# A change to a kernel

A Trainium2 kernel in Tile for eight cores. Each change is traced through the code before it is run; then its result is given, and at the end why.

## The kernel

This version passes the check below.

~~~python
from concourse import mybir
import concourse.bass as bass
from concourse.masks import make_identity
from concourse.libnrt import (
    PhysicalAddress,
    get_dma_mask_from_physical,
    logical_to_physical_core_id,
)
BF = mybir.dt.bfloat16
F32 = mybir.dt.float32
ALU = mybir.AluOpType
ACTF = mybir.ActivationFunctionType
ENG = mybir.EngineType
EPS = 1e-5
CADD = 0.25
BSC = 1.0 / (128 * CADD)
NB = 16
CH = 4
NCH = NB // CH
T = CH * 128
def input_shard_spec():
    ax = ("core_a", "core_b", "hbm")
    return {"x": (ax, None, None), "adj": (ax, None, None)}
def kernel(tc, ins, outs):
    nc = tc.nc
    x, adj, out = ins["x"][:, :, :], ins["adj"][:, :, :], outs[0][:, :, :]
    from contextlib import ExitStack
    with ExitStack() as st:
        const = st.enter_context(tc.sbuf_pool(name="const", bufs=1))
        work = st.enter_context(tc.sbuf_pool(name="work", bufs=2))
        hpool = st.enter_context(tc.sbuf_pool(name="hp", bufs=3))
        pph = st.enter_context(tc.psum_pool(name="pph", bufs=2))
        ppo = st.enter_context(tc.psum_pool(name="ppo", bufs=1))
        pm = st.enter_context(tc.psum_pool(name="pm", bufs=3))
        xin = const.tile([128, NB, 128], BF, name="xin")
        adjn = const.tile([128, NB, 128], BF, name="adjn")
        wr = const.tile([128, 256], BF, name="wr")
        gb = const.tile([128, 2], BF, name="gb")
        brow = const.tile([1, 128], BF, name="brow")
        w1raw = const.tile([128, 8, 256], BF, name="w1raw")
        b1row = const.tile([1, 2048], BF, name="b1row")
        w2 = const.tile([128, 8, 256], BF, name="w2")
        wg = const.tile([128, 8], BF, name="wg")
        bgrow = const.tile([1, 8], BF, name="bgrow")
        b2x = const.tile([32, CH, 128], BF, name="b2x")
        xr = x.rearrange("b n d -> n b d")
        ar = adj.rearrange("b n d -> n b d")
        def ldx(c):
            nc.sync.dma_start(out=xin[:, c * CH:(c + 1) * CH], in_=xr[:, c * CH:(c + 1) * CH])
        def lda(c):
            nc.sync.dma_start(out=adjn[:, c * CH:(c + 1) * CH], in_=ar[:, c * CH:(c + 1) * CH])
        ldx(0)
        nc.scalar.dma_start(out=wr[:, 0:128], in_=ins["L0_gnn_W_rel"][:, :])
        nc.scalar.dma_start(out=wr[:, 128:256], in_=ins["L0_gnn_W_root"][:, :])
        nc.gpsimd.dma_start(out=gb[:, 0:1], in_=ins["L0_gnn_ln_gamma"][:].unsqueeze(1))
        nc.gpsimd.dma_start(out=gb[:, 1:2], in_=ins["L0_gnn_ln_beta"][:].unsqueeze(1))
        nc.scalar.dma_start(out=brow[:], in_=ins["L0_gnn_b_rel"][:].unsqueeze(0))
        lda(0)
        nc.sync.dma_start(out=w1raw[:], in_=ins["L0_ffn_W1"][:, :, :].rearrange("e d h -> d e h"))
        nc.scalar.dma_start(out=b1row[:], in_=ins["L0_ffn_b1"][:, :].rearrange("e h -> (e h)").unsqueeze(0))
        nc.scalar.dma_start(out=wg[:], in_=ins["L0_ffn_Wg"][:, :])
        nc.scalar.dma_start(out=bgrow[:], in_=ins["L0_ffn_bg"][:].unsqueeze(0))
        ldx(1)
        lda(1)
        nc.sync.dma_start(out=w2[:], in_=ins["L0_ffn_W2"][:, :, :].rearrange("e (p two) d -> p e (two d)", two=2))
        for c in range(2, NCH):
            ldx(c)
            lda(c)
        ident = const.tile([128, 128], BF, name="ident")
        make_identity(nc, ident[:])
        cen = const.tile([128, 128], BF, name="cen")
        nc.vector.tensor_scalar(cen[:], ident[:], -1.0 / 128, None, op0=ALU.add)
        bsc = const.tile([1, 128], BF, name="bsc")
        nc.vector.memset(bsc[:], BSC)
        mhalf = const.tile([128, 8], F32, name="mhalf")
        nc.vector.memset(mhalf[:], -0.5)
        nc.vector.memset(b2x[:], 0.0)
        for j in range(CH):
            nc.gpsimd.dma_start(out=b2x[j * 8:(j + 1) * 8, j, :], in_=ins["L0_ffn_b2"][:, :])
        gbf = const.tile([128, 2], F32, name="gbf")
        nc.vector.tensor_copy(gbf[:], gb[:])
        wrg = const.tile([128, 256], BF, name="wrg")
        nc.vector.tensor_scalar(wrg[:], wr[:], gbf[:, 0:1], None, op0=ALU.mult)
        ones = const.tile([128, 128], BF, name="ones")
        nc.vector.memset(ones[:], BSC)
        bbc = const.tile([128, 128], BF, name="bbc")
        nc.vector.tensor_scalar(bbc[:], ones[:], gbf[:, 1:2], None, op0=ALU.mult)
        wc = const.tile([128, 256], BF, name="wc")
        p = pm.tile([128, 512], F32, name="pm")
        nc.tensor.matmul(p[:, 0:256], lhsT=cen[:], rhs=wrg[:], start=True, stop=False)
        nc.tensor.matmul(p[:, 0:256], lhsT=bbc[:], rhs=wr[:], start=False, stop=False)
        nc.tensor.matmul(p[:, 128:256], lhsT=bsc[:], rhs=brow[:], start=False, stop=True)
        nc.scalar.copy(wc[:], p[:, 0:256])
        wgh = const.tile([128, 8], BF, name="wgh")
        wgl = const.tile([128, 8], BF, name="wgl")
        p = pm.tile([128, 512], F32, name="pm")
        nc.tensor.matmul(p[:, 0:8], lhsT=cen[:], rhs=wg[:], start=True, stop=False)
        nc.tensor.matmul(p[:, 0:8], lhsT=bsc[:], rhs=bgrow[:], start=False, stop=True)
        nc.vector.tensor_copy(wgh[:], p[:, 0:8])
        nc.vector.tensor_tensor(wgl[:], p[:, 0:8], wgh[:], op=ALU.subtract)
        w1c = const.tile([128, 8, 256], BF, name="w1c")
        def prep_w1():
            for q in range(4):
                p = pm.tile([128, 512], F32, name="pm")
                nc.tensor.matmul(p[:], lhsT=cen[:], rhs=w1raw[:, 2 * q:2 * q + 2, :], start=True, stop=False)
                nc.tensor.matmul(p[:], lhsT=bsc[:], rhs=b1row[:, q * 512:(q + 1) * 512], start=False, stop=True)
                nc.scalar.copy(w1c[:, 2 * q:2 * q + 2, :], p[:])
        adjT = const.tile([128, NB, 128], BF, name="adjT")
        def prep_adj(c):
            p = pm.tile([128, CH, 128], BF, name="pm")
            for j in range(CH):
                nc.tensor.transpose(p[:, j], adjn[:, c * CH + j], ident[:])
            nc.scalar.copy(adjT[:, c * CH:(c + 1) * CH], p[:])
        x1 = const.tile([128, NB, 128], F32, name="x1")
        outsb = const.tile([128, NB, 128], BF, name="outsb")
        big = const.tile([128, NCH, 8, T], BF, name="big")
        def stats(src):
            s6 = work.tile([128, CH, 6], F32, name="s6")
            mv = work.tile([128, CH, 2], F32, name="mv")
            for j in range(CH):
                nc.vector.bn_stats(s6[:, j], src[:, j])
            for j in range(CH):
                nc.vector.bn_aggr(mv[:, j], s6[:, j])
            return mv
        def gnn(c):
            xs = xin[:, c * CH:(c + 1) * CH]
            mv = stats(xs)
            vv = work.tile([128, 2, CH], F32, name="vv")
            nc.vector.tensor_scalar(vv[:, 0], mv[:, :, 1], 1.0 + EPS, EPS * EPS, op0=ALU.mult, op1=ALU.add)
            nc.vector.tensor_scalar(vv[:, 1], mv[:, :, 1], EPS, None, op0=ALU.add)
            sc = work.tile([128, 2, CH], F32, name="sc")
            nc.gpsimd.tensor_tensor(sc[:], vv[:], mhalf[:].rearrange("p (a b) -> p a b", a=2), op=ALU.pow)
            sb = work.tile([128, 2, CH], F32, name="sb")
            nc.vector.scalar_tensor_tensor(sb[:, 0], mv[:, :, 0], -1.0, sc[:, 0], op0=ALU.mult, op1=ALU.mult)
            nc.vector.scalar_tensor_tensor(sb[:, 1], mv[:, :, 0], -1.0, sc[:, 1], op0=ALU.mult, op1=ALU.mult)
            nc.vector.tensor_scalar(sb[:, 0], sb[:, 0], CADD, None, op0=ALU.add)
            s1p = work.tile([128, CH], F32, name="s1p")
            nc.vector.tensor_scalar(s1p[:], sc[:, 1], 1.0, None, op0=ALU.add)
            xh = work.tile([128, CH, 128], BF, name="xh")
            for j in range(CH):
                nc.vector.tensor_scalar(xh[:, j], xs[:, j], sc[:, 0, j:j + 1], sb[:, 0, j:j + 1], op0=ALU.mult, op1=ALU.add)
            res = work.tile([128, CH, 128], F32, name="res")
            for j in range(CH):
                nc.gpsimd.tensor_scalar(res[:, j], xs[:, j], s1p[:, j:j + 1], sb[:, 1, j:j + 1], op0=ALU.mult, op1=ALU.add)
            pt = pm.tile([128, CH, 128], BF, name="pm")
            for j in range(CH):
                nc.tensor.transpose(pt[:, j], xh[:, j], ident[:])
            xhT = work.tile([128, CH, 128], BF, name="xhT")
            nc.vector.tensor_copy(xhT[:], pt[:])
            pa = pm.tile([128, CH, 128], F32, name="pm")
            for j in range(CH):
                nc.tensor.matmul(pa[:, j], lhsT=xhT[:, j], rhs=wc[:, 0:128], start=True, stop=True)
            hw = work.tile([128, CH, 128], BF, name="hw")
            nc.vector.tensor_copy(hw[:], pa[:])
            pb = pm.tile([128, CH, 128], F32, name="pm")
            for j in range(CH):
                nc.tensor.matmul(pb[:, j], lhsT=xhT[:, j], rhs=wc[:, 128:256], start=True, stop=False)
                nc.tensor.matmul(pb[:, j], lhsT=adjT[:, c * CH + j], rhs=hw[:, j], start=False, stop=True)
            xc = x1[:, c * CH:(c + 1) * CH]
            nc.vector.scalar_tensor_tensor(xc, pb[:], 0.0, res[:], op0=ALU.max, op1=ALU.add)
        def route(c):
            xc = x1[:, c * CH:(c + 1) * CH]
            mv = stats(xc)
            ve = work.tile([128, CH], F32, name="ve")
            nc.vector.tensor_scalar(ve[:], mv[:, :, 1], EPS, None, op0=ALU.add)
            rs = work.tile([128, CH], F32, name="rs")
            nc.gpsimd.tensor_tensor(rs[:], ve[:], mhalf[:, 0:CH], op=ALU.pow)
            rb = work.tile([128, CH], F32, name="rb")
            nc.vector.scalar_tensor_tensor(rb[:], mv[:, :, 0], -1.0, rs[:], op0=ALU.mult, op1=ALU.mult)
            nc.vector.tensor_scalar(rb[:], rb[:], CADD, None, op0=ALU.add)
            xf = work.tile([128, CH, 128], BF, name="xf")
            for j in range(CH):
                nc.vector.tensor_scalar(xf[:, j], xc[:, j], rs[:, j:j + 1], rb[:, j:j + 1], op0=ALU.mult, op1=ALU.add)
            pt = pm.tile([128, CH, 128], BF, name="pm")
            for j in range(CH):
                nc.tensor.transpose(pt[:, j], xf[:, j], ident[:])
            xT = work.tile([128, CH, 128], BF, name="xT")
            nc.vector.tensor_copy(xT[:], pt[:])
            pg = pm.tile([128, CH, 8], F32, name="pm")
            for j in range(CH):
                nc.tensor.matmul(pg[:, j], lhsT=xT[:, j], rhs=wgh[:], start=True, stop=False)
                nc.tensor.matmul(pg[:, j], lhsT=xT[:, j], rhs=wgl[:], start=False, stop=True)
            sg = work.tile([128, CH, 8], F32, name="sg")
            nc.vector.tensor_copy(sg[:], pg[:])
            t8 = work.tile([128, CH, 8], F32, name="t8")
            for j in range(CH):
                nc.vector.max(t8[:, j], sg[:, j])
            m = work.tile([128, CH, 8], BF, name="m")
            nc.vector.tensor_tensor(m[:], sg[:], t8[:, :, 1:2].to_broadcast([128, CH, 8]), op=ALU.is_ge)
            pmt = pm.tile([32, 128], BF, name="pm")
            nc.tensor.transpose(pmt[:], m[:].rearrange("p j e -> p (j e)"), ident[:])
            mT = work.tile([32, 128], BF, name="mT")
            nc.vector.tensor_copy(mT[:], pmt[:])
            row = work.tile([1, CH, 8, 128], BF, name="row")
            nc.sync.dma_start(out=row[:].rearrange("o j e t -> o (j e) t"), in_=mT[:])
            mbc = work.tile([128, CH, 8, 128], BF, name="mbc")
            nc.gpsimd.partition_broadcast(mbc[:].rearrange("p j e t -> p (j e t)"), row[:].rearrange("p j e t -> p (j e t)"), channels=128)
            xe = work.tile([128, 8, CH, 128], BF, name="xe")
            for e in range(8):
                nc.vector.tensor_tensor(xe[:, e], xT[:], mbc[:, :, e, :], op=ALU.mult)
            return xe, mT
        def ffn(c, xe, mT):
            po = ppo.tile([128, CH, 128], F32, name="po")
            for j in range(CH):
                nc.tensor.matmul(po[:, j], lhsT=mT[:], rhs=b2x[:, j], start=(j == 0), stop=False)
            for e in range(8):
                ph = pph.tile([128, 2, T], F32, name="ph")
                for k in range(2):
                    nc.tensor.matmul(ph[:, k], lhsT=w1c[:, e, k::2], rhs=xe[:, e], start=True, stop=True)
                h = hpool.tile([128, 2, T], BF, name="h")
                nc.scalar.activation(h[:], ph[:], ACTF.Gelu)
                for k in range(2):
                    for j in range(CH):
                        nc.tensor.matmul(
                            po[:, j], lhsT=h[:, k, j * 128:(j + 1) * 128], rhs=w2[:, e, k * 128:(k + 1) * 128],
                            start=False, stop=(e == 7 and k == 1 and j == CH - 1),
                        )
            nc.vector.tensor_tensor(outsb[:, c * CH:(c + 1) * CH], po[:], x1[:, c * CH:(c + 1) * CH], op=ALU.add)
        orr = out.rearrange("(r c j) n d -> c n r j d", r=8, c=NCH)
        def send(cc, c):
            for arm in tc.SwitchCoreId([ENG.Pool, ENG.SP], n=256):
                r = arm.logical % 8
                pd = logical_to_physical_core_id(arm.logical - r, arm.node_id_4 & 1, trn_type="TRN2")
                mine = outsb[:, c * CH:(c + 1) * CH]
                if r == 0:
                    if c == 0:
                        cc.wait_entry_barrier(synchronizes=[big[:]])
                    nc.sync.dma_start(out=orr[c, :, 0], in_=mine)
                    cc.wait_inc(cc.sems[c], 3 * 16 + 4 * 8, acquire=[big[:, c, 1:8]])
                    for j in range(CH):
                        nc.sync.dma_start(out=orr[c, :, 1:8, j], in_=big[:, c, 1:8, j * 128:(j + 1) * 128])
                else:
                    to = PhysicalAddress.from_phys(pd)
                    cc.remote_dma(
                        big[:, c, r], mine.rearrange("p j d -> p (j d)"), remote_sem=cc.sems[c], pid=to.pnc, routing_id=to.rid,
                        dma_engine_mask=get_dma_mask_from_physical(arm.pa.phys, pd),
                    )
        with tc.collective(replica_groups=[list(range(8))], shared_outs=[big[:]], sems=NCH) as cc:
            prep_adj(0)
            gnn(0)
            prep_w1()
            xm = {0: route(0)}
            prep_adj(1)
            gnn(1)
            xm[1] = route(1)
            for c in range(NCH):
                if c + 2 < NCH:
                    prep_adj(c + 2)
                    gnn(c + 2)
                ffn(c, *xm[c])
                if c + 2 < NCH:
                    xm[c + 2] = route(c + 2)
                send(cc, c)
~~~

## The check

Each version is built for the chip and then run in the instruction-level simulator with its race detector on. The run must end, and the outputs must be finite and agree with the reference within bounds. A version can fail by a data race, a semaphore race, a deadlock, NaN or inf, wrong values, a read of memory that it has not written, or a refusal by the build. The simulator fills memory that was never written with NaN and refuses most reads of bytes that still belong to an earlier tile. Tile gives a tile its slot at its first write; tiles of one tag take their slots in the order in which the code first writes them, while other ready work may be reordered; a deadlock over slots is found when the kernel is built. The race detector takes semaphore waits and drains, with what follows from them, as order. Queue order serves between TensorE's matmuls and transposes, except in the row-tile case below; on another engine it does not order a compute instruction's write after an earlier compute instruction's read, whatever the distance. It also counts as data races, when nothing orders them, two engines on one PSUM bank and 32-partition quadrant, reads included; two matmuls from different row tiles of one tiling mode into one bank and quadrant; and two Pool instructions in which different Q7 cores both read or both write the same 16 partitions, the cores being counted from each operand's start partition. A wait on an engine's compute instruction covers its earlier compute instructions. Most reads of SBUF or PSUM bytes last written under another tensor's name are refused, padding included.

## Change 1, to the kernel above

~~~diff
--- before.py
+++ after.py
@@ -15,9 +15,95 @@
 CADD = 0.25
 BSC = 1.0 / (128 * CADD)
 NB = 16
-CH = 4
-NCH = NB // CH
-T = CH * 128
+SZ = [2, 4, 4, 4, 2]
+PE_MASK = (0,)
+OFF = [sum(SZ[:i]) for i in range(len(SZ))]
+NCH = len(SZ)
+LAT = 150
+class Sched:
+    def __init__(self, slots):
+        self.tasks, self.order, self.soft = {}, [], []
+        self.slots = dict(slots)
+    def at(self, name, time):
+        self.tasks[name] = dict(name=name, opts={}, deps=[], done=time, eng=None, fn=None, alloc=None, free=None, lat=0)
+    def add(self, name, opts, fn, deps=(), alloc=None, free=None, lat=0, also=()):
+        for d in deps:
+            assert d in self.tasks, (name, d)
+        self.tasks[name] = dict(name=name, opts=opts, fn=fn, deps=list(deps), alloc=alloc, free=free, lat=lat, done=None, eng=None, also=also)
+        self.order.append(name)
+    def link(self, a, b, w):
+        self.soft.append((a, b, w))
+    def run(self):
+        T = self.tasks
+        succ = {n: [] for n in T}
+        for n in self.order:
+            for d in T[n]["deps"]:
+                succ[d].append((n, None))
+        for a, b, w in self.soft:
+            succ[a].append((b, w))
+        rank = {}
+        def rk(n):
+            if n not in rank:
+                t = T[n]
+                c = min(t["opts"].values()) if t["opts"] else 0
+                r = c + t["lat"]
+                for m, w in succ[n]:
+                    r = max(r, (c + t["lat"] + LAT if w is None else w) + rk(m))
+                rank[n] = r
+            return rank[n]
+        for n in reversed(self.order):
+            rk(n)
+        free = {}
+        for n in self.order:
+            for e in T[n]["opts"]:
+                free[e] = 0
+        slots = {k: [0] * v for k, v in self.slots.items()}
+        left = list(self.order)
+        out = []
+        while left:
+            ready = {}
+            for n in left:
+                t = T[n]
+                if any(T[d]["done"] is None for d in t["deps"]):
+                    continue
+                if t["alloc"] and not slots[t["alloc"]]:
+                    continue
+                ready[n] = t
+            best = None
+            for e in free:
+                pick = None
+                for n, t in ready.items():
+                    if e not in t["opts"]:
+                        continue
+                    r = max([0] + [T[d]["done"] + (LAT if T[d]["eng"] not in (None, e) else 0) for d in t["deps"]])
+                    if t["alloc"]:
+                        r = max(r, min(slots[t["alloc"]]) + LAT)
+                    st = max(r, free[e])
+                    for e2 in t["also"]:
+                        st = max(st, free[e2])
+                    if len(t["opts"]) > 1 and any(max(r, free[o]) + co < st + t["opts"][e] for o, co in t["opts"].items() if o != e):
+                        continue
+                    key = (max(0, st - free[e] - 60), -rank[n])
+                    if pick is None or key < pick[0]:
+                        pick = (key, st, n)
+                if pick and (best is None or pick[1] < best[0]):
+                    best = (pick[1], pick[2], e)
+            assert best, "no task can start"
+            st, n, e = best
+            t = T[n]
+            if t["alloc"]:
+                slots[t["alloc"]].remove(min(slots[t["alloc"]]))
+            end = st + t["opts"][e]
+            free[e] = end
+            for e2, c2 in t["also"].items() if t["also"] else ():
+                free[e2] = st + c2
+            t["done"], t["eng"] = end + t["lat"], e
+            if t["free"]:
+                slots[t["free"]].append(end)
+            left.remove(n)
+            out.append((st, e, n))
+            t["fn"](e) if len(t["opts"]) > 1 else t["fn"]()
+        return out
 def input_shard_spec():
     ax = ("core_a", "core_b", "hbm")
     return {"x": (ax, None, None), "adj": (ax, None, None)}
@@ -26,228 +112,334 @@
     x, adj, out = ins["x"][:, :, :], ins["adj"][:, :, :], outs[0][:, :, :]
     from contextlib import ExitStack
     with ExitStack() as st:
+        st.enter_context(tc.manual_schedule(engines={ENG.PE, ENG.Activation, ENG.DVE, ENG.Pool, ENG.SP}))
         const = st.enter_context(tc.sbuf_pool(name="const", bufs=1))
-        work = st.enter_context(tc.sbuf_pool(name="work", bufs=2))
-        hpool = st.enter_context(tc.sbuf_pool(name="hp", bufs=3))
+        work = st.enter_context(tc.sbuf_pool(name="work", bufs=5))
+        xpool = st.enter_context(tc.sbuf_pool(name="xp", bufs=3))
+        hpool = st.enter_context(tc.sbuf_pool(name="hp", bufs=4))
         pph = st.enter_context(tc.psum_pool(name="pph", bufs=2))
         ppo = st.enter_context(tc.psum_pool(name="ppo", bufs=1))
         pm = st.enter_context(tc.psum_pool(name="pm", bufs=3))
         xin = const.tile([128, NB, 128], BF, name="xin")
         adjn = const.tile([128, NB, 128], BF, name="adjn")
         wr = const.tile([128, 256], BF, name="wr")
-        gb = const.tile([128, 2], BF, name="gb")
-        brow = const.tile([1, 128], BF, name="brow")
+        rows = const.tile([1, 3, 128], BF, name="rows")
         w1raw = const.tile([128, 8, 256], BF, name="w1raw")
         b1row = const.tile([1, 2048], BF, name="b1row")
         w2 = const.tile([128, 8, 256], BF, name="w2")
         wg = const.tile([128, 8], BF, name="wg")
         bgrow = const.tile([1, 8], BF, name="bgrow")
-        b2x = const.tile([32, CH, 128], BF, name="b2x")
+        b2 = const.tile([8, 128], BF, name="b2")
         xr = x.rearrange("b n d -> n b d")
         ar = adj.rearrange("b n d -> n b d")
-        def ldx(c):
-            nc.sync.dma_start(out=xin[:, c * CH:(c + 1) * CH], in_=xr[:, c * CH:(c + 1) * CH])
-        def lda(c):
-            nc.sync.dma_start(out=adjn[:, c * CH:(c + 1) * CH], in_=ar[:, c * CH:(c + 1) * CH])
-        ldx(0)
-        nc.scalar.dma_start(out=wr[:, 0:128], in_=ins["L0_gnn_W_rel"][:, :])
-        nc.scalar.dma_start(out=wr[:, 128:256], in_=ins["L0_gnn_W_root"][:, :])
-        nc.gpsimd.dma_start(out=gb[:, 0:1], in_=ins["L0_gnn_ln_gamma"][:].unsqueeze(1))
-        nc.gpsimd.dma_start(out=gb[:, 1:2], in_=ins["L0_gnn_ln_beta"][:].unsqueeze(1))
-        nc.scalar.dma_start(out=brow[:], in_=ins["L0_gnn_b_rel"][:].unsqueeze(0))
-        lda(0)
-        nc.sync.dma_start(out=w1raw[:], in_=ins["L0_ffn_W1"][:, :, :].rearrange("e d h -> d e h"))
-        nc.scalar.dma_start(out=b1row[:], in_=ins["L0_ffn_b1"][:, :].rearrange("e h -> (e h)").unsqueeze(0))
-        nc.scalar.dma_start(out=wg[:], in_=ins["L0_ffn_Wg"][:, :])
-        nc.scalar.dma_start(out=bgrow[:], in_=ins["L0_ffn_bg"][:].unsqueeze(0))
-        ldx(1)
-        lda(1)
-        nc.sync.dma_start(out=w2[:], in_=ins["L0_ffn_W2"][:, :, :].rearrange("e (p two) d -> p e (two d)", two=2))
-        for c in range(2, NCH):
-            ldx(c)
-            lda(c)
+        def sl(c):
+            return slice(OFF[c], OFF[c] + SZ[c])
         ident = const.tile([128, 128], BF, name="ident")
         make_identity(nc, ident[:])
+        warm = const.tile([128, 2], F32, name="warm")
+        nc.vector.memset(warm[:], 0.0)
+        nc.scalar.activation(warm[:, 0:1], warm[:, 1:2], ACTF.Gelu)
+        mhalf = const.tile([128, 8], F32, name="mhalf")
+        nc.vector.memset(mhalf[:], -0.5)
+        one = const.tile([1, 1], BF, name="one")
+        nc.vector.memset(one[:], 1.0)
+        bsc = const.tile([1, 128], BF, name="bsc")
+        nc.vector.memset(bsc[:], BSC)
+        ones = const.tile([128, 128], BF, name="ones")
+        nc.vector.memset(ones[:], BSC)
         cen = const.tile([128, 128], BF, name="cen")
         nc.vector.tensor_scalar(cen[:], ident[:], -1.0 / 128, None, op0=ALU.add)
-        bsc = const.tile([1, 128], BF, name="bsc")
-        nc.vector.memset(bsc[:], BSC)
-        mhalf = const.tile([128, 8], F32, name="mhalf")
-        nc.vector.memset(mhalf[:], -0.5)
-        nc.vector.memset(b2x[:], 0.0)
-        for j in range(CH):
-            nc.gpsimd.dma_start(out=b2x[j * 8:(j + 1) * 8, j, :], in_=ins["L0_ffn_b2"][:, :])
+        S = Sched({"pm": 3, "pph": 2, "ppo": 1})
+        def load(name, dst, src, time, eng=nc.sync):
+            eng.dma_start(out=dst, in_=src)
+            S.at(name, time)
+        load("x0", xin[:, sl(0)], xr[:, sl(0)], 2300)
+        load("wr0", wr[:, 0:128], ins["L0_gnn_W_rel"][:, :], 2700)
+        load("r0", rows[:, 0], ins["L0_gnn_ln_gamma"][:].unsqueeze(0), 2800)
+        load("wr1", wr[:, 128:256], ins["L0_gnn_W_root"][:, :], 3300)
+        load("r1", rows[:, 1], ins["L0_gnn_ln_beta"][:].unsqueeze(0), 3400, nc.gpsimd)
+        load("r2", rows[:, 2], ins["L0_gnn_b_rel"][:].unsqueeze(0), 3400, nc.gpsimd)
+        load("a0", adjn[:, sl(0)], ar[:, sl(0)], 4000)
+        load("x1", xin[:, sl(1)], xr[:, sl(1)], 4700)
+        load("w1", w1raw[:], ins["L0_ffn_W1"][:, :, :].rearrange("e d h -> d e h"), 6300)
+        load("a1", adjn[:, sl(1)], ar[:, sl(1)], 7000)
+        load("b1", b1row[:], ins["L0_ffn_b1"][:, :].rearrange("e h -> (e h)").unsqueeze(0), 7000)
+        load("wg", wg[:], ins["L0_ffn_Wg"][:, :], 7000)
+        load("bg", bgrow[:], ins["L0_ffn_bg"][:].unsqueeze(0), 7000)
+        load("x2", xin[:, sl(2)], xr[:, sl(2)], 7800)
+        load("w2", w2[:], ins["L0_ffn_W2"][:, :, :].rearrange("e (p two) d -> p e (two d)", two=2), 9400)
+        load("b2", b2[:], ins["L0_ffn_b2"][:, :], 9400)
+        load("a2", adjn[:, sl(2)], ar[:, sl(2)], 10200)
+        load("x3", xin[:, sl(3)], xr[:, sl(3)], 11000)
+        load("a3", adjn[:, sl(3)], ar[:, sl(3)], 11800)
+        load("x4", xin[:, sl(4)], xr[:, sl(4)], 12200)
+        load("a4", adjn[:, sl(4)], ar[:, sl(4)], 12600)
         gbf = const.tile([128, 2], F32, name="gbf")
-        nc.vector.tensor_copy(gbf[:], gb[:])
         wrg = const.tile([128, 256], BF, name="wrg")
-        nc.vector.tensor_scalar(wrg[:], wr[:], gbf[:, 0:1], None, op0=ALU.mult)
-        ones = const.tile([128, 128], BF, name="ones")
-        nc.vector.memset(ones[:], BSC)
         bbc = const.tile([128, 128], BF, name="bbc")
-        nc.vector.tensor_scalar(bbc[:], ones[:], gbf[:, 1:2], None, op0=ALU.mult)
         wc = const.tile([128, 256], BF, name="wc")
-        p = pm.tile([128, 512], F32, name="pm")
-        nc.tensor.matmul(p[:, 0:256], lhsT=cen[:], rhs=wrg[:], start=True, stop=False)
-        nc.tensor.matmul(p[:, 0:256], lhsT=bbc[:], rhs=wr[:], start=False, stop=False)
-        nc.tensor.matmul(p[:, 128:256], lhsT=bsc[:], rhs=brow[:], start=False, stop=True)
-        nc.scalar.copy(wc[:], p[:, 0:256])
         wgh = const.tile([128, 8], BF, name="wgh")
         wgl = const.tile([128, 8], BF, name="wgl")
-        p = pm.tile([128, 512], F32, name="pm")
-        nc.tensor.matmul(p[:, 0:8], lhsT=cen[:], rhs=wg[:], start=True, stop=False)
-        nc.tensor.matmul(p[:, 0:8], lhsT=bsc[:], rhs=bgrow[:], start=False, stop=True)
-        nc.vector.tensor_copy(wgh[:], p[:, 0:8])
-        nc.vector.tensor_tensor(wgl[:], p[:, 0:8], wgh[:], op=ALU.subtract)
         w1c = const.tile([128, 8, 256], BF, name="w1c")
-        def prep_w1():
-            for q in range(4):
-                p = pm.tile([128, 512], F32, name="pm")
+        adjT = const.tile([128, NB, 128], BF, name="adjT")
+        x1 = const.tile([128, NB, 128], F32, name="x1")
+        outsb = const.tile([128, NB, 128], BF, name="outsb")
+        big = const.tile([128, 8, NB, 128], BF, name="big")
+        S.at("ident", 1000)
+        S.at("cen", 1300)
+        PE, ACT, DVE, POOL, SP = "PE", "ACT", "DVE", "POOL", "SP"
+        P = {}
+        def f():
+            P["gb"] = p = pm.tile([128, 512], F32, name="pm")
+            nc.tensor.matmul(p[:, 0:1], lhsT=rows[:, 0], rhs=one[:], start=True, stop=False)
+            nc.tensor.matmul(p[:, 1:2], lhsT=rows[:, 1], rhs=one[:], start=False, stop=True)
+        S.add("gbT", {PE: 120}, f, ["r0", "r1"], alloc="pm")
+        S.add("gbf", {DVE: 67}, lambda: nc.vector.tensor_copy(gbf[:], P["gb"][:, 0:2]), ["gbT"], free="pm")
+        S.add("wrg", {DVE: 196}, lambda: nc.vector.tensor_scalar(wrg[:], wr[:], gbf[:, 0:1], None, op0=ALU.mult), ["gbf", "wr0", "wr1"])
+        S.add("bbc", {DVE: 163}, lambda: nc.vector.tensor_scalar(bbc[:], ones[:], gbf[:, 1:2], None, op0=ALU.mult), ["gbf"])
+        def f():
+            P["wc"] = p = pm.tile([128, 512], F32, name="pm")
+            nc.tensor.matmul(p[:, 0:256], lhsT=cen[:], rhs=wrg[:], start=True, stop=False)
+            nc.tensor.matmul(p[:, 0:256], lhsT=bbc[:], rhs=wr[:], start=False, stop=False)
+            nc.tensor.matmul(p[:, 128:256], lhsT=bsc[:], rhs=rows[:, 2], start=False, stop=True)
+        S.add("wcm", {PE: 540}, f, ["wrg", "bbc", "cen", "r2"], alloc="pm")
+        S.add("wc", {ACT: 264}, lambda: nc.scalar.copy(wc[:], P["wc"][:, 0:256]), ["wcm"], free="pm")
+        def f():
+            P["wg"] = p = pm.tile([128, 512], F32, name="pm")
+            nc.tensor.matmul(p[:, 0:8], lhsT=cen[:], rhs=wg[:], start=True, stop=False)
+            nc.tensor.matmul(p[:, 0:8], lhsT=bsc[:], rhs=bgrow[:], start=False, stop=True)
+        S.add("wgm", {PE: 120}, f, ["wg", "bg", "cen"], alloc="pm")
+        def f():
+            nc.vector.tensor_copy(wgh[:], P["wg"][:, 0:8])
+            nc.vector.tensor_tensor(wgl[:], P["wg"][:, 0:8], wgh[:], op=ALU.subtract)
+        S.add("wgs", {DVE: 200}, f, ["wgm"], free="pm")
+        def w1prep(q):
+            def f():
+                P["w1", q] = p = pm.tile([128, 512], F32, name="pm")
                 nc.tensor.matmul(p[:], lhsT=cen[:], rhs=w1raw[:, 2 * q:2 * q + 2, :], start=True, stop=False)
                 nc.tensor.matmul(p[:], lhsT=bsc[:], rhs=b1row[:, q * 512:(q + 1) * 512], start=False, stop=True)
-                nc.scalar.copy(w1c[:, 2 * q:2 * q + 2, :], p[:])
-        adjT = const.tile([128, NB, 128], BF, name="adjT")
-        def prep_adj(c):
-            p = pm.tile([128, CH, 128], BF, name="pm")
-            for j in range(CH):
-                nc.tensor.transpose(p[:, j], adjn[:, c * CH + j], ident[:])
-            nc.scalar.copy(adjT[:, c * CH:(c + 1) * CH], p[:])
-        x1 = const.tile([128, NB, 128], F32, name="x1")
-        outsb = const.tile([128, NB, 128], BF, name="outsb")
-        big = const.tile([128, NCH, 8, T], BF, name="big")
-        def stats(src):
-            s6 = work.tile([128, CH, 6], F32, name="s6")
-            mv = work.tile([128, CH, 2], F32, name="mv")
-            for j in range(CH):
-                nc.vector.bn_stats(s6[:, j], src[:, j])
-            for j in range(CH):
-                nc.vector.bn_aggr(mv[:, j], s6[:, j])
-            return mv
-        def gnn(c):
-            xs = xin[:, c * CH:(c + 1) * CH]
-            mv = stats(xs)
-            vv = work.tile([128, 2, CH], F32, name="vv")
-            nc.vector.tensor_scalar(vv[:, 0], mv[:, :, 1], 1.0 + EPS, EPS * EPS, op0=ALU.mult, op1=ALU.add)
-            nc.vector.tensor_scalar(vv[:, 1], mv[:, :, 1], EPS, None, op0=ALU.add)
-            sc = work.tile([128, 2, CH], F32, name="sc")
-            nc.gpsimd.tensor_tensor(sc[:], vv[:], mhalf[:].rearrange("p (a b) -> p a b", a=2), op=ALU.pow)
-            sb = work.tile([128, 2, CH], F32, name="sb")
-            nc.vector.scalar_tensor_tensor(sb[:, 0], mv[:, :, 0], -1.0, sc[:, 0], op0=ALU.mult, op1=ALU.mult)
-            nc.vector.scalar_tensor_tensor(sb[:, 1], mv[:, :, 0], -1.0, sc[:, 1], op0=ALU.mult, op1=ALU.mult)
-            nc.vector.tensor_scalar(sb[:, 0], sb[:, 0], CADD, None, op0=ALU.add)
-            s1p = work.tile([128, CH], F32, name="s1p")
-            nc.vector.tensor_scalar(s1p[:], sc[:, 1], 1.0, None, op0=ALU.add)
-            xh = work.tile([128, CH, 128], BF, name="xh")
-            for j in range(CH):
-                nc.vector.tensor_scalar(xh[:, j], xs[:, j], sc[:, 0, j:j + 1], sb[:, 0, j:j + 1], op0=ALU.mult, op1=ALU.add)
-            res = work.tile([128, CH, 128], F32, name="res")
-            for j in range(CH):
-                nc.gpsimd.tensor_scalar(res[:, j], xs[:, j], s1p[:, j:j + 1], sb[:, 1, j:j + 1], op0=ALU.mult, op1=ALU.add)
-            pt = pm.tile([128, CH, 128], BF, name="pm")
-            for j in range(CH):
-                nc.tensor.transpose(pt[:, j], xh[:, j], ident[:])
-            xhT = work.tile([128, CH, 128], BF, name="xhT")
-            nc.vector.tensor_copy(xhT[:], pt[:])
-            pa = pm.tile([128, CH, 128], F32, name="pm")
-            for j in range(CH):
-                nc.tensor.matmul(pa[:, j], lhsT=xhT[:, j], rhs=wc[:, 0:128], start=True, stop=True)
-            hw = work.tile([128, CH, 128], BF, name="hw")
-            nc.vector.tensor_copy(hw[:], pa[:])
-            pb = pm.tile([128, CH, 128], F32, name="pm")
-            for j in range(CH):
-                nc.tensor.matmul(pb[:, j], lhsT=xhT[:, j], rhs=wc[:, 128:256], start=True, stop=False)
-                nc.tensor.matmul(pb[:, j], lhsT=adjT[:, c * CH + j], rhs=hw[:, j], start=False, stop=True)
-            xc = x1[:, c * CH:(c + 1) * CH]
-            nc.vector.scalar_tensor_tensor(xc, pb[:], 0.0, res[:], op0=ALU.max, op1=ALU.add)
-        def route(c):
-            xc = x1[:, c * CH:(c + 1) * CH]
-            mv = stats(xc)
-            ve = work.tile([128, CH], F32, name="ve")
-            nc.vector.tensor_scalar(ve[:], mv[:, :, 1], EPS, None, op0=ALU.add)
-            rs = work.tile([128, CH], F32, name="rs")
-            nc.gpsimd.tensor_tensor(rs[:], ve[:], mhalf[:, 0:CH], op=ALU.pow)
-            rb = work.tile([128, CH], F32, name="rb")
-            nc.vector.scalar_tensor_tensor(rb[:], mv[:, :, 0], -1.0, rs[:], op0=ALU.mult, op1=ALU.mult)
-            nc.vector.tensor_scalar(rb[:], rb[:], CADD, None, op0=ALU.add)
-            xf = work.tile([128, CH, 128], BF, name="xf")
-            for j in range(CH):
-                nc.vector.tensor_scalar(xf[:, j], xc[:, j], rs[:, j:j + 1], rb[:, j:j + 1], op0=ALU.mult, op1=ALU.add)
-            pt = pm.tile([128, CH, 128], BF, name="pm")
-            for j in range(CH):
-                nc.tensor.transpose(pt[:, j], xf[:, j], ident[:])
-            xT = work.tile([128, CH, 128], BF, name="xT")
-            nc.vector.tensor_copy(xT[:], pt[:])
-            pg = pm.tile([128, CH, 8], F32, name="pm")
-            for j in range(CH):
-                nc.tensor.matmul(pg[:, j], lhsT=xT[:, j], rhs=wgh[:], start=True, stop=False)
-                nc.tensor.matmul(pg[:, j], lhsT=xT[:, j], rhs=wgl[:], start=False, stop=True)
-            sg = work.tile([128, CH, 8], F32, name="sg")
-            nc.vector.tensor_copy(sg[:], pg[:])
-            t8 = work.tile([128, CH, 8], F32, name="t8")
-            for j in range(CH):
-                nc.vector.max(t8[:, j], sg[:, j])
-            m = work.tile([128, CH, 8], BF, name="m")
-            nc.vector.tensor_tensor(m[:], sg[:], t8[:, :, 1:2].to_broadcast([128, CH, 8]), op=ALU.is_ge)
-            pmt = pm.tile([32, 128], BF, name="pm")
-            nc.tensor.transpose(pmt[:], m[:].rearrange("p j e -> p (j e)"), ident[:])
-            mT = work.tile([32, 128], BF, name="mT")
-            nc.vector.tensor_copy(mT[:], pmt[:])
-            row = work.tile([1, CH, 8, 128], BF, name="row")
-            nc.sync.dma_start(out=row[:].rearrange("o j e t -> o (j e) t"), in_=mT[:])
-            mbc = work.tile([128, CH, 8, 128], BF, name="mbc")
-            nc.gpsimd.partition_broadcast(mbc[:].rearrange("p j e t -> p (j e t)"), row[:].rearrange("p j e t -> p (j e t)"), channels=128)
-            xe = work.tile([128, 8, CH, 128], BF, name="xe")
+            S.add(f"w1m{q}", {PE: 640}, f, ["w1", "b1", "cen"], alloc="pm")
+            S.add(f"w1c{q}", {ACT: 478}, lambda: nc.scalar.copy(w1c[:, 2 * q:2 * q + 2, :], P["w1", q][:]), [f"w1m{q}"], free="pm")
+        for q in range(4):
+            w1prep(q)
+        engs = {DVE: nc.vector, POOL: nc.gpsimd}
+        def lnrow(e, dst, src, j, scale, bias):
+            if e == ACT:
+                nc.scalar.activation(dst[:, j], src[:, j], ACTF.Identity, scale=scale[:, j:j + 1], bias=bias[:, j:j + 1])
+            else:
+                engs[e].tensor_scalar(dst[:, j], src[:, j], scale[:, j:j + 1], bias[:, j:j + 1], op0=ALU.mult, op1=ALU.add)
+        def front(c):
+            n, X = SZ[c], f"{c}."
+            xs, xc = xin[:, sl(c)], x1[:, sl(c)]
+            W = lambda shape, dt, name: work.tile(shape, dt, name=name)
+            small = n * 128 * 83 // 100 + 55
+            po2 = {2: 664, 4: 983}[n]
+            t = P[c] = {}
+            def f():
+                p = P[X + "at"] = pm.tile([128, n, 128], BF, name="pm")
+                for j in range(n):
+                    nc.tensor.transpose(p[:, j], adjn[:, OFF[c] + j], ident[:])
+            S.add(X + "at", {PE: 70 * n}, f, [f"a{c}", "ident"], alloc="pm")
+            S.add(X + "adjT", {ACT: small}, lambda: nc.scalar.copy(adjT[:, sl(c)], P[X + "at"][:]), [X + "at"], free="pm")
+            def stats(src, a):
+                t[a + "s6"] = W([128, n, 6], F32, a + "s6")
+                t[a + "mv"] = W([128, n, 2], F32, a + "mv")
+                for j in range(n):
+                    nc.vector.bn_stats(t[a + "s6"][:, j], src[:, j])
+                for j in range(n):
+                    nc.vector.bn_aggr(t[a + "mv"][:, j], t[a + "s6"][:, j])
+            def f():
+                stats(xs, "a")
+                t["vv"] = W([128, 2, n], F32, "vv")
+                nc.vector.tensor_scalar(t["vv"][:, 0], t["amv"][:, :, 1], 1.0 + EPS, EPS * EPS, op0=ALU.mult, op1=ALU.add)
+            S.add(X + "st1", {DVE: 277 * n + 120}, f, [f"x{c}"])
+            S.add(X + "vv1", {DVE: 72}, lambda: nc.vector.tensor_scalar(t["vv"][:, 1], t["amv"][:, :, 1], EPS, None, op0=ALU.add), [X + "st1"])
+            def f():
+                t["sc"] = W([128, 2, n], F32, "sc")
+                nc.gpsimd.tensor_tensor(t["sc"][:, 0], t["vv"][:, 0], mhalf[:, 0:n], op=ALU.pow)
+            S.add(X + "pw2", {POOL: po2}, f, [X + "st1"])
+            S.add(X + "pw1", {POOL: po2}, lambda: nc.gpsimd.tensor_tensor(t["sc"][:, 1], t["vv"][:, 1], mhalf[:, 0:n], op=ALU.pow), [X + "vv1", X + "pw2"])
+            def f():
+                t["sb"] = W([128, 2, n], F32, "sb")
+                nc.vector.scalar_tensor_tensor(t["sb"][:, 0], t["amv"][:, :, 0], -1.0, t["sc"][:, 0], op0=ALU.mult, op1=ALU.mult)
+                nc.vector.tensor_scalar(t["sb"][:, 0], t["sb"][:, 0], CADD, None, op0=ALU.add)
+                t["xh"] = W([128, n, 128], BF, "xh")
+            S.add(X + "sb0", {DVE: 250}, f, [X + "pw2"])
+            for j in range(n):
+                S.add(X + f"xh{j}", {DVE: 223, POOL: 421, ACT: 400}, lambda e, j=j: lnrow(e, t["xh"], xs, j, t["sc"][:, 0], t["sb"][:, 0]), [X + "sb0"])
+            def f():
+                nc.vector.scalar_tensor_tensor(t["sb"][:, 1], t["amv"][:, :, 0], -1.0, t["sc"][:, 1], op0=ALU.mult, op1=ALU.mult)
+                t["s1p"] = W([128, n], F32, "s1p")
+                nc.vector.tensor_scalar(t["s1p"][:], t["sc"][:, 1], 1.0, None, op0=ALU.add)
+                t["res"] = W([128, n, 128], F32, "res")
+            S.add(X + "sb1", {DVE: 144}, f, [X + "pw1", X + "sb0"])
+            for j in range(n):
+                S.add(X + f"res{j}", {POOL: 421, DVE: 256, ACT: 400}, lambda e, j=j: lnrow(e, t["res"], xs, j, t["s1p"], t["sb"][:, 1]), [X + "sb1"])
+            for q in range(n // 2):
+                def f(q=q):
+                    if q == 0:
+                        t["u"] = W([128, n, 2, 128], BF, "u")
+                    p = t["pu", q] = pm.tile([128, 2, 2, 128], F32, name="pm")
+                    for j in range(2):
+                        nc.tensor.matmul(p[:, j, 0], lhsT=t["xh"][:, 2 * q + j], rhs=adjT[:, OFF[c] + 2 * q + j], start=(j == 0), stop=False)
+                        nc.tensor.matmul(p[:, j, 1], lhsT=t["xh"][:, 2 * q + j], rhs=ident[:], start=False, stop=(j == 1))
+                S.add(X + f"pu{q}", {PE: 280}, (lambda f: lambda: f())(f), [X + f"xh{2 * q}", X + f"xh{2 * q + 1}", X + "adjT"] + ([X + f"pu{q - 1}"] if q else []), alloc="pm")
+                def g(e, q=q):
+                    (nc.scalar.copy if e == ACT else nc.vector.tensor_copy)(t["u"][:, 2 * q:2 * q + 2], t["pu", q][:])
+                S.add(X + f"u{q}", {ACT: 478, DVE: 602}, (lambda g: lambda e: g(e))(g), [X + f"pu{q}"], free="pm")
+            def f():
+                p = t["pb"] = pm.tile([128, n, 128], F32, name="pm")
+                for j in range(n):
+                    nc.tensor.matmul(p[:, j], lhsT=t["u"][:, j, 0], rhs=wc[:, 0:128], start=(j == 0), stop=False)
+                    nc.tensor.matmul(p[:, j], lhsT=t["u"][:, j, 1], rhs=wc[:, 128:256], start=False, stop=(j == n - 1))
+            S.add(X + "pb", {PE: 140 * n}, f, [X + f"u{q}" for q in range(n // 2)] + ["wc"], alloc="pm")
+            S.add(X + "x1", {DVE: 66 + 134 * n}, lambda: nc.vector.scalar_tensor_tensor(xc, t["pb"][:], 0.0, t["res"][:], op0=ALU.max, op1=ALU.add),
+                  [X + "pb"] + [X + f"res{j}" for j in range(n)], free="pm")
+            def f():
+                stats(xc, "b")
+                t["ve"] = W([128, n], F32, "ve")
+                nc.vector.tensor_scalar(t["ve"][:], t["bmv"][:, :, 1], EPS, None, op0=ALU.add)
+            S.add(X + "st2", {DVE: 277 * n + 140}, f, [X + "x1"])
+            def f():
+                t["rs"] = W([128, n], F32, "rs")
+                nc.gpsimd.tensor_tensor(t["rs"][:], t["ve"][:], mhalf[:, 0:n], op=ALU.pow)
+            S.add(X + "pw3", {POOL: po2}, f, [X + "st2"])
+            def f():
+                t["rb"] = W([128, n], F32, "rb")
+                nc.vector.scalar_tensor_tensor(t["rb"][:], t["bmv"][:, :, 0], -1.0, t["rs"][:], op0=ALU.mult, op1=ALU.mult)
+                nc.vector.tensor_scalar(t["rb"][:], t["rb"][:], CADD, None, op0=ALU.add)
+                t["xf"] = W([128, n, 128], BF, "xf")
+            S.add(X + "rb", {DVE: 250}, f, [X + "pw3"])
+            for j in range(n):
+                S.add(X + f"xf{j}", {DVE: 256, POOL: 421, ACT: 400}, lambda e, j=j: lnrow(e, t["xf"], xc, j, t["rs"], t["rb"]), [X + "rb"])
+            def f():
+                p = t["pt"] = pm.tile([128, n, 128], BF, name="pm")
+                for j in range(n):
+                    nc.tensor.transpose(p[:, j], t["xf"][:, j], ident[:])
+            S.add(X + "pt", {PE: 70 * n}, f, [X + f"xf{j}" for j in range(n)], alloc="pm")
+            def f(e):
+                t["xT"] = W([128, n, 128], BF, "xT")
+                (nc.scalar.copy if e == ACT else nc.vector.tensor_copy)(t["xT"][:], t["pt"][:])
+            S.add(X + "xT", {ACT: small, DVE: 66 * n + 66}, f, [X + "pt"], free="pm")
+            def f():
+                p = t["pg"] = pm.tile([128, n, 8], F32, name="pm")
+                for j in range(n):
+                    nc.tensor.matmul(p[:, j], lhsT=t["xT"][:, j], rhs=wgh[:], start=(j == 0), stop=False)
+                    nc.tensor.matmul(p[:, j], lhsT=t["xT"][:, j], rhs=wgl[:], start=False, stop=(j == n - 1))
+            S.add(X + "pg", {PE: 60 * n}, f, [X + "xT", "wgs"], alloc="pm")
+            def f():
+                t["sg"] = W([128, n, 8], F32, "sg")
+                nc.vector.tensor_copy(t["sg"][:], t["pg"][:])
+                t8 = W([128, n, 8], F32, "t8")
+                for j in range(n):
+                    nc.vector.max(t8[:, j], t["sg"][:, j])
+                t["m"] = W([128, n, 8], BF, "m")
+                nc.vector.tensor_tensor(t["m"][:], t["sg"][:], t8[:, :, 1:2].to_broadcast([128, n, 8]), op=ALU.is_ge)
+            S.add(X + "m", {DVE: 77 * n + 330}, f, [X + "pg"], free="pm")
+            def f():
+                p = t["pmt"] = pm.tile([8, n, 128], BF, name="pm")
+                for j in range(n):
+                    nc.tensor.transpose(p[:, j], t["m"][:, j], ident[:])
+            S.add(X + "pmt", {PE: 70 * n}, f, [X + "m"], alloc="pm")
+            def f(e):
+                t["mT"] = W([8, n, 128], BF, "mT")
+                (nc.scalar.copy if e == ACT else nc.vector.tensor_copy)(t["mT"][:], t["pmt"][:])
+            S.add(X + "mT", {DVE: 66 * n + 66, ACT: small}, f, [X + "pmt"], free="pm")
+            if c in PE_MASK:
+                for g in range(2):
+                    def f(g=g):
+                        if g == 0:
+                            t["xe"] = xpool.tile([128, 8, n, 128], BF, name="xe")
+                        p = t["pe", g] = pph.tile([128, 4, n, 128], F32, name="ph")
+                        for e in range(4):
+                            for j in range(n):
+                                nc.tensor.matmul(
+                                    p[:, e, j], lhsT=t["m"][:, j, 4 * g + e:4 * g + e + 1].to_broadcast([128, 128]), rhs=ident[:],
+                                    start=(e % 2 == 0 and j == 0), stop=(e % 2 == 1 and j == n - 1),
+                                )
+                    S.add(X + f"pe{g}", {PE: 280 * n}, (lambda f: lambda: f())(f), [X + "m"] + ([X + f"pe{g - 1}"] if g else []), alloc="pph")
+                    for e in range(4):
+                        def f(e=e, g=g):
+                            nc.vector.tensor_tensor(t["xe"][:, 4 * g + e], t["xT"][:], t["pe", g][:, e], op=ALU.mult)
+                        S.add(X + f"xe{4 * g + e}", {DVE: 66 + 134 * n}, (lambda f: lambda: f())(f), [X + f"pe{g}"] + ([X + f"xe{4 * g + e - 1}"] if e else []),
+                              free="pph" if e == 3 else None)
+            else:
+                for e in range(8):
+                    def f(e=e):
+                        if e == 0:
+                            t["mbc"] = xpool.tile([128, 8, n, 128], BF, name="mbc")
+                            t["xe"] = xpool.tile([128, 8, n, 128], BF, name="xe")
+                        nc.sync.dma_start(
+                            out=t["mbc"][:, e].rearrange("p j t -> p (j t)"),
+                            in_=t["mT"][e:e + 1].rearrange("p j t -> p (j t)").unsqueeze(1).to_broadcast([1, 128, n * 128]),
+                        )
+                    S.add(X + f"mb{e}", {SP: 555}, (lambda f: lambda: f())(f), [X + "mT"] + ([X + f"mb{e - 1}"] if e else []), lat=2000)
+                    S.add(X + f"xe{e}", {DVE: 66 + 67 * n, POOL: 140 + 240 * n},
+                          (lambda ee: lambda e: engs[e].tensor_tensor(t["xe"][:, ee], t["xT"][:], t["mbc"][:, ee], op=ALU.mult))(e), [X + f"mb{e}"])
+        def ffn(c):
+            n, X = SZ[c], f"{c}."
+            t = P[c]
+            def f():
+                t["po"] = ppo.tile([128, n, 128], F32, name="po")
+                for j in range(n):
+                    nc.tensor.matmul(t["po"][:, j], lhsT=t["mT"][:, j], rhs=b2[:], start=(j == 0), stop=False)
+            S.add(X + "b2", {PE: 70 * n}, f, [X + "mT", "b2"], alloc="ppo")
             for e in range(8):
-                nc.vector.tensor_tensor(xe[:, e], xT[:], mbc[:, :, e, :], op=ALU.mult)
-            return xe, mT
-        def ffn(c, xe, mT):
-            po = ppo.tile([128, CH, 128], F32, name="po")
-            for j in range(CH):
-                nc.tensor.matmul(po[:, j], lhsT=mT[:], rhs=b2x[:, j], start=(j == 0), stop=False)
-            for e in range(8):
-                ph = pph.tile([128, 2, T], F32, name="ph")
-                for k in range(2):
-                    nc.tensor.matmul(ph[:, k], lhsT=w1c[:, e, k::2], rhs=xe[:, e], start=True, stop=True)
-                h = hpool.tile([128, 2, T], BF, name="h")
-                nc.scalar.activation(h[:], ph[:], ACTF.Gelu)
-                for k in range(2):
-                    for j in range(CH):
-                        nc.tensor.matmul(
-                            po[:, j], lhsT=h[:, k, j * 128:(j + 1) * 128], rhs=w2[:, e, k * 128:(k + 1) * 128],
-                            start=False, stop=(e == 7 and k == 1 and j == CH - 1),
-                        )
-            nc.vector.tensor_tensor(outsb[:, c * CH:(c + 1) * CH], po[:], x1[:, c * CH:(c + 1) * CH], op=ALU.add)
-        orr = out.rearrange("(r c j) n d -> c n r j d", r=8, c=NCH)
+                def f(e=e):
+                    ph = t["ph", e] = pph.tile([128, 2, 512], F32, name="ph")
+                    for k in range(2):
+                        nc.tensor.matmul(ph[:, k, 0:n * 128], lhsT=w1c[:, e, k::2], rhs=t["xe"][:, e], start=True, stop=True)
+                S.add(X + f"W1{e}", {PE: 132 * n}, (lambda f: lambda: f())(f), [X + f"xe{e}", f"w1c{e // 2}"], alloc="pph")
+                def f(e=e):
+                    t["h", e] = hpool.tile([128, 2, n * 128], BF, name="h")
+                    nc.scalar.activation(t["h", e][:], t["ph", e][:, :, 0:n * 128], ACTF.Gelu)
+                S.add(X + f"G{e}", {ACT: 192 + 178 * n}, (lambda f: lambda: f())(f), [X + f"W1{e}"], free="pph")
+                def f(e=e):
+                    for k in range(2):
+                        for j in range(n):
+                            nc.tensor.matmul(
+                                t["po"][:, j], lhsT=t["h", e][:, k, j * 128:(j + 1) * 128], rhs=w2[:, e, k * 128:(k + 1) * 128],
+                                start=False, stop=(e == 7 and k == 1 and j == n - 1),
+                            )
+                S.add(X + f"W2{e}", {PE: 132 * n}, (lambda f: lambda: f())(f), [X + f"G{e}", X + (f"W2{e - 1}" if e else "b2"), "w2"])
+            S.add(X + "fin", {DVE: 66 + 134 * n},
+                  lambda: nc.vector.tensor_tensor(outsb[:, sl(c)], t["po"][:], x1[:, sl(c)], op=ALU.add), [X + "W27"], free="ppo")
+        orr = out.rearrange("(r b) n d -> n r b d", r=8)
         def send(cc, c):
+            n = SZ[c]
             for arm in tc.SwitchCoreId([ENG.Pool, ENG.SP], n=256):
                 r = arm.logical % 8
                 pd = logical_to_physical_core_id(arm.logical - r, arm.node_id_4 & 1, trn_type="TRN2")
-                mine = outsb[:, c * CH:(c + 1) * CH]
+                mine = outsb[:, sl(c)]
                 if r == 0:
                     if c == 0:
                         cc.wait_entry_barrier(synchronizes=[big[:]])
-                    nc.sync.dma_start(out=orr[c, :, 0], in_=mine)
-                    cc.wait_inc(cc.sems[c], 3 * 16 + 4 * 8, acquire=[big[:, c, 1:8]])
-                    for j in range(CH):
-                        nc.sync.dma_start(out=orr[c, :, 1:8, j], in_=big[:, c, 1:8, j * 128:(j + 1) * 128])
+                    nc.sync.dma_start(out=orr[:, 0, sl(c)], in_=mine)
+                    cc.wait_inc(cc.sems[c], 3 * 16 + 4 * 8, acquire=[big[:, 1:8, sl(c)]])
+                    for j in range(n):
+                        nc.sync.dma_start(out=orr[:, 1:8, OFF[c] + j], in_=big[:, 1:8, OFF[c] + j])
                 else:
                     to = PhysicalAddress.from_phys(pd)
                     cc.remote_dma(
-                        big[:, c, r], mine.rearrange("p j d -> p (j d)"), remote_sem=cc.sems[c], pid=to.pnc, routing_id=to.rid,
+                        big[:, r, sl(c)].rearrange("p j d -> p (j d)"), mine.rearrange("p j d -> p (j d)"),
+                        remote_sem=cc.sems[c], pid=to.pnc, routing_id=to.rid,
                         dma_engine_mask=get_dma_mask_from_physical(arm.pa.phys, pd),
                     )
-        with tc.collective(replica_groups=[list(range(8))], shared_outs=[big[:]], sems=NCH) as cc:
-            prep_adj(0)
-            gnn(0)
-            prep_w1()
-            xm = {0: route(0)}
-            prep_adj(1)
-            gnn(1)
-            xm[1] = route(1)
-            for c in range(NCH):
-                if c + 2 < NCH:
-                    prep_adj(c + 2)
-                    gnn(c + 2)
-                ffn(c, *xm[c])
-                if c + 2 < NCH:
-                    xm[c + 2] = route(c + 2)
-                send(cc, c)
+        for c in range(NCH):
+            front(c)
+        for c in range(NCH):
+            ffn(c)
+        seq = [(c, e) for c in range(NCH) for e in range(8)]
+        for (c, e), (c2, e2) in zip(seq, seq[1:]):
+            w = 1290 * SZ[c] // 4
+            S.link(f"{c}.W1{e}", f"{c2}.W1{e2}", w)
+            S.link(f"{c}.W2{e}", f"{c2}.W2{e2}", w)
+        box = {}
+        cm = tc.collective(replica_groups=[list(range(8))], shared_outs=[big[:]], sems=NCH)
+        def enter():
+            box["cc"] = cm.__enter__()
+        S.add("open", {POOL: 600}, enter, ["0.pw3"])
+        for c in range(NCH):
+            S.add(f"send{c}", {POOL: 300}, (lambda c: lambda: send(box["cc"], c))(c), [f"{c}.fin", "open"] + ([f"send{c - 1}"] if c else []), also={SP: 3000 + 400 * SZ[c]})
+        log = S.run()
+        cm.__exit__(None, None, None)
~~~

### Trace

1. Hunks in order.
 - Constants: `SZ = [2, 4, 4, 4, 2]`, `OFF` = 0, 2, 6, 10, 14, `NCH` = 5, and a list scheduler `Sched` that calls task closures in a modelled order.
 - Pools: `manual_schedule` on five engines; `work` bufs 5, new `xp` bufs 3, `hp` bufs 4. PSUM pools keep 2, 1 and 3 bufs.
 - Loads: gamma, beta and b_rel become `rows`; `b2x` becomes `b2` [8,128].
 - GNN: `pa`, `xhT` and `hw` give way to `pu` and `u`.
 - Route: mask by matmul for chunk 0, by eight broadcast DMAs for the others.
 - FFN: `ph` is [128,2,512], half used when n=2.
 - Send: `big` is [128,8,NB,128]; the collective is entered by hand in task `open`.

2. Space. `pph` holds [128,2,512] F32, 4 KiB or two banks, twice: 4 banks. The mask tile [128,4,2,128] F32 is also 4 KiB. With `ppo` 1 and `pm` 3 the total is 8 banks, exactly PSUM. In SBUF, `xe` and `mbc` at 8 KiB × 3 each are 48 KiB, `work` about 9 KiB × 5, `hp` 8 KiB, `big` 32 KiB, other constants about 50 KiB. That is near 185 KiB against about 208.

3. Closures. Are loop variables caught late? `f` is bound at `S.add`, or through `(lambda f: lambda: f())(f)`, with `e=e`, `q=q`, `g=g` defaults. The name `g` is first a function, later an integer, but `u` binds it through `(lambda g: lambda e: g(e))(g)`. Every `t[...]` entry is made by a dependency: `t["res"]` in `sb1`, `t["xh"]` in `sb0`, `t["xf"]` in `rb`. In the non-mask route `t["xe"]` is made in `mb0`, and the `mb` tasks are chained. No missing key.

4. Gamma and beta. `nc.tensor.matmul(p[:, 0:1], lhsT=rows[:, 0], rhs=one[:], start=True` clears the bank's bits; the second product, with `start=False`, meets clear bits in column 1 and overwrites. `gbf` reads `p[:, 0:2]`, both written. `one` and `rows` are written under those names first.

5. GNN algebra. `pu[:, j, 0]` is xhᵀ·adjT, the transpose of adj·xh; `pu[:, j, 1]` against `ident` is xhᵀ. Then `pb` = (adj·xh)·W_rel + xh·W_root, as before by associativity. The CADD offset still gives zero through the centred part and one through the BSC part per row of `xh`. The bfloat16 rounding now falls on adj·xh rather than on xh·W_rel; the size of `adj` is not printed, so its effect can be larger, but it remains a bfloat16 rounding.

6. Flags. `pu` fills one bank: start at j=0, slot 0 only, the rest overwrite clear bits. In `pb`, j=1 slot 0 has a clear bit and overwrites, then the root product adds. `pg` is alike. In the mask tile each e covers 256 fp32, so e=0,1 share a bank and e=2,3 the next; `start=(e % 2 == 0 and j == 0)` starts each bank once. The PSUM page of the Trainium skill states this rule: the first matmul in a bank clears its bits, later ones overwrite where clear. `po` keeps one start at j=0 in the `b2` product, and all W2 products add.

7. Mask content. The stationary operand is column e of `m` repeated 128 times, a zero step; times `ident` it gives m[t,j,e] on every partition. The `xe` multiply has one PSUM input, which VectorE may take.
 For others, `mT` [8,n,128] holds expert e on partition e; the DMA reads `mT[e:e+1]` with a zero step over 128 into `mbc[:, e]`. The repeated side is the source, which the DMA page allows, and destination elements are named once. Element counts agree: 128 × n × 128.

8. Partial `ph`. For n=2 the products write `ph[:, k, 0:256]` and Gelu reads the same range; nothing unwritten is read.

9. Output. `orr[:, 0, sl(c)]` is rows b of core 0; `big[:, 1:8, OFF[c] + j]` [128,7,128] meets `orr[:, 1:8, OFF[c] + j]`. The last chunk reaches 14+1 = 15. Senders write `big[:, r, sl(c)]`, contiguous, and the wait acquires just that range. Count 48+32 = 80 per chunk comes from the same seven senders on 128 partitions, with one semaphore for each of five chunks.

10. PSUM slots in manual order. Can `pm` lock? Each allocating task is called only when a slot is still unused or an earlier call has freed one, and each freeing task (`adjT`, `u`, `x1`, `m`, and the rest) needs no further `pm` tile. `pph` is freed by Gelu or by `xe3`/`xe7`, `ppo` by `fin`. Both mask tiles hold both `pph` slots until `xe3`, then W1 gets in.

11. Slots that `Sched` does not model. Each `work` name is allocated once per chunk, five in five slots. `xe` of chunk 3 needs chunk 0's W17; by modelled times x3 arrives at 11000 and two LayerNorms plus a 2000 DMA follow, after chunk 0's last W1. Chunk 4 needs chunk 1's W17; if its DVE multiply is early it merely waits for PE and ACT work which normally needs no later DVE task.

12. `h`, four slots, is tighter. Gelu of chunk 1 may run ahead while `1.b2` waits for `0.fin`. `fin` has a low rank (no link to the next `b2`), so DVE may prefer front tasks. A cycle needs `1.G4` and then `1.W16` to be placed before `1.W20`: G4 would wait for the slot of G0, PE would wait for G4's `ph`. That requires `fin` delayed about 3 to 4 µs, given Gelus of 904. DVE must have no idle moment in that span; the pow waits on Pool and the mask DMA latency leave such moments. This stays possible, not shown.

13. Sends. On core 0, SP waits for chunk c before later `mb` DMAs, but the other cores' sends need nothing from core 0 beyond its entry, made in `open`. `send{c}` is chained and follows `fin`. No cycle between cores.

14. Pool. All Pool arithmetic starts at partition 0 over 128 partitions, so each core keeps its own sixteen. ACT Identity takes [128,1] F32 scale and bias, legal. The generated semaphores cover the mixed writers of `xh`, `xf` and `xe`.

15. Weighing. No certain fault was found. The chief risk is the unmodelled `hp` slots with a low-rank `fin`, which would be a deadlock; next is rounding in `u`. The riskiest new access is the zero-step mask product. The forecast is a pass.

Verdict before the run: it passes the check (chance of passing: 68 in 100).

### Result

The version deadlocked.

~~~text
concourse.bass_interp.DeadlockException: Deadlock detected!
Tile h_795 (needed by I-796, InstActivation from kernel.py::395) is waiting for a slot of tag 'h' (without tag= or offset=, a tile's tag is its name) of pool 'hp' (bufs=4); all of that tag's slots are held by h_724, h_746, h_766, h_776.
Tile ph_822 (needed by I-823, InstMatmult from kernel.py::391) is waiting for a slot of tag 'ph' (without tag= or offset=, a tile's tag is its name) of pool 'pph' (bufs=2); all of that tag's slots are held by ph_783, ph_808.
If the tiles on a line above must be live at the same time, raise bufs= for their tag or give some of them another tag.
Core 0, ins I-824, InstMatmult from kernel.py::391 deadlocked waiting for instruction I-823, InstMatmult from kernel.py::391 to start in instruction I-824
Core 0, ins I-826, InstActivation from kernel.py::395 deadlocked waiting for instruction I-796, InstActivation from kernel.py::395 to start in instruction I-826
Core 0, ins I-836, InstMatmult from kernel.py::342 deadlocked waiting for instruction I-824, InstMatmult from kernel.py::391 to start in instruction I-836
Core 0, ins I-837, InstMatmult from kernel.py::342 deadlocked waiting for instruction I-836, InstMatmult from kernel.py::342 to start in instruction I-837
Core 0, ins I-838, InstMatmult from kernel.py::342 deadlocked waiting for instruction I-837, InstMatmult from kernel.py::342 to start in instruction I-838
Core 0, ins I-841, InstActivation from kernel.py::395 deadlocked waiting for instruction I-824, InstMatmult from kernels/t
~~~

## Trying a fix

Step 12 found it: `h_795` is its fifth Gelu behind four held `h` tiles, `ph_783` and `ph_808` fill `pph`, and W1's I-823 and I-824 block PE. `Sched` must count `hp`; `xp` from step 11 is the same slip.

~~~diff
--- before.py
+++ after.py
@@ -150,5 +150,5 @@
         cen = const.tile([128, 128], BF, name="cen")
         nc.vector.tensor_scalar(cen[:], ident[:], -1.0 / 128, None, op0=ALU.add)
-        S = Sched({"pm": 3, "pph": 2, "ppo": 1})
+        S = Sched({"pm": 3, "pph": 2, "ppo": 1, "hp": 4, "xp": 3})
         def load(name, dst, src, time, eng=nc.sync):
             eng.dma_start(out=dst, in_=src)
@@ -363,5 +363,5 @@
                             nc.vector.tensor_tensor(t["xe"][:, 4 * g + e], t["xT"][:], t["pe", g][:, e], op=ALU.mult)
                         S.add(X + f"xe{4 * g + e}", {DVE: 66 + 134 * n}, (lambda f: lambda: f())(f), [X + f"pe{g}"] + ([X + f"xe{4 * g + e - 1}"] if e else []),
-                              free="pph" if e == 3 else None)
+                              alloc="xp" if g == 0 and e == 0 else None, free="pph" if e == 3 else None)
             else:
                 for e in range(8):
@@ -374,5 +374,5 @@
                             in_=t["mT"][e:e + 1].rearrange("p j t -> p (j t)").unsqueeze(1).to_broadcast([1, 128, n * 128]),
                         )
-                    S.add(X + f"mb{e}", {SP: 555}, (lambda f: lambda: f())(f), [X + "mT"] + ([X + f"mb{e - 1}"] if e else []), lat=2000)
+                    S.add(X + f"mb{e}", {SP: 555}, (lambda f: lambda: f())(f), [X + "mT"] + ([X + f"mb{e - 1}"] if e else []), alloc=None if e else "xp", lat=2000)
                     S.add(X + f"xe{e}", {DVE: 66 + 67 * n, POOL: 140 + 240 * n},
                           (lambda ee: lambda e: engs[e].tensor_tensor(t["xe"][:, ee], t["xT"][:], t["mbc"][:, ee], op=ALU.mult))(e), [X + f"mb{e}"])
@@ -390,9 +390,11 @@
                     for k in range(2):
                         nc.tensor.matmul(ph[:, k, 0:n * 128], lhsT=w1c[:, e, k::2], rhs=t["xe"][:, e], start=True, stop=True)
-                S.add(X + f"W1{e}", {PE: 132 * n}, (lambda f: lambda: f())(f), [X + f"xe{e}", f"w1c{e // 2}"], alloc="pph")
+                S.add(X + f"W1{e}", {PE: 132 * n}, (lambda f: lambda: f())(f),
+                      [X + f"xe{e}", f"w1c{e // 2}"] + ([X + f"W1{e - 1}"] if e else [f"{c - 1}.W17"] if c else []),
+                      alloc="pph", free="xp" if e == 7 else None)
                 def f(e=e):
                     t["h", e] = hpool.tile([128, 2, n * 128], BF, name="h")
                     nc.scalar.activation(t["h", e][:], t["ph", e][:, :, 0:n * 128], ACTF.Gelu)
-                S.add(X + f"G{e}", {ACT: 192 + 178 * n}, (lambda f: lambda: f())(f), [X + f"W1{e}"], free="pph")
+                S.add(X + f"G{e}", {ACT: 192 + 178 * n}, (lambda f: lambda: f())(f), [X + f"W1{e}"], alloc="hp", free="pph")
                 def f(e=e):
                     for k in range(2):
@@ -402,5 +404,5 @@
                                 start=False, stop=(e == 7 and k == 1 and j == n - 1),
                             )
-                S.add(X + f"W2{e}", {PE: 132 * n}, (lambda f: lambda: f())(f), [X + f"G{e}", X + (f"W2{e - 1}" if e else "b2"), "w2"])
+                S.add(X + f"W2{e}", {PE: 132 * n}, (lambda f: lambda: f())(f), [X + f"G{e}", X + (f"W2{e - 1}" if e else "b2"), "w2"], free="hp")
             S.add(X + "fin", {DVE: 66 + 134 * n},
                   lambda: nc.vector.tensor_tensor(outsb[:, sl(c)], t["po"][:], x1[:, sl(c)], op=ALU.add), [X + "W27"], free="ppo")
~~~

Each Gelu is now placed only after a W2 has freed an `h` slot, and each chunk's `xe` and `mbc` only after an earlier chunk's last W1, so the emitted order never needs a later release. The W1 chain keeps later chunks from taking the slots first. No space is added. The risks are an assertion in `Sched` if slots go out of order, and a rounding, send or race fault that the deadlock hid. A pass is likelier than not. Chance of passing: 77 in 100.

The patched version passed the check.

The run confirms that the patched version builds and passes; it was not run on a chip. The patch cures the ordering. "Each Gelu" and "each chunk's" are too wide: the first four `h` and first three `xp` takes wait for no release. "keeps later chunks from taking the slots first" fails for `xp`, which the unchained `mb0` tasks take. The run does not show that all three, the `hp` count, the `xp` count and the W1 chain, are needed. Raising `bufs` of `hp`, which the message offers, was not tried.

## Why change 1 failed

The rule, from the check's text and the message: an instruction cannot start until its tile has a slot, so a fixed engine order must place each release where the next take does not block it. `manual_schedule` fixes that order. Before the change, `ffn` wrote W1, Gelu and W2 expert by expert, so the W2 that releases an `h` was written before that slot was asked for again.

On a chip. The build stops while the instructions are being ordered, so no program exists and nothing reaches a chip.

The trace in hindsight. Step 12 drew a cycle of the right shape, then left it at "This stays possible, not shown", because `fin` would have to be late by "about 3 to 4 µs" and DVE would have idle moments. Step 15 named it the chief risk and still forecast a pass. That rested on a modelled timeline that was never worked out.

Step 12 also took one route only, `b2` waiting for `fin`. In the failing version `W1{e}` depends on `xe{e}` and `w1c`, not on `W1{e - 1}` or the previous chunk, while W2 is strictly chained by `W2{e - 1}`. Nothing in `Sched` bounded how far Gelus ran ahead of W2. The run does not tell which route it took.

Step 10 closed `pph` with "freed by Gelu" without asking whether the Gelu could get its `h`. Step 11 let `xp` pass on times as well; the patched version counts it, and no run showed that it would have locked.

To carry over. When a hand-written scheduler fixes the engine order, check that it counts the slots of every pool whose tiles its tasks write and reuse, and that the tasks taking slots cannot run ahead of the in-order tasks that release them. A missing pool found this way must be closed by the order of takes and releases, not by an estimate of times. It is no proof of a deadlock by itself: `hp` was shown to lock here, `xp` was not.
